# A change to a kernel

A Trainium2 kernel in Tile for eight cores. Each change is traced through the code before it is run; then its result is given, and at the end why.

## The inputs

From the reference program:

~~~python
kernel_name = 'mk_xattn_ffn_d2_seqx_r4_316195'
~~~

The reference program's inputs, by name, type and shape, before any split over the cores:

~~~text
x: bfloat16 [16, 112, 256]
ctx_1024: bfloat16 [16, 375, 256]
L0_xattn_Wq: bfloat16 [256, 256]
L0_xattn_bq: bfloat16 [256]
L0_xattn_Wk: bfloat16 [256, 256]
L0_xattn_bk: bfloat16 [256]
L0_xattn_Wv: bfloat16 [256, 256]
L0_xattn_bv: bfloat16 [256]
L0_xattn_Wo: bfloat16 [256, 256]
L0_xattn_bo: bfloat16 [256]
L0_ffn_classifier_weight: bfloat16 [40, 256]
L0_ffn_e_score_correction_bias: bfloat16 [40]
L0_ffn_gate_up_proj: bfloat16 [40, 256, 256]
L0_ffn_down_proj: bfloat16 [32, 256, 128]
L1_xattn_Wq: bfloat16 [256, 256]
L1_xattn_bq: bfloat16 [256]
L1_xattn_Wk: bfloat16 [256, 256]
L1_xattn_bk: bfloat16 [256]
L1_xattn_Wv: bfloat16 [256, 256]
L1_xattn_bv: bfloat16 [256]
L1_xattn_Wp: bfloat16 [256, 256]
L1_xattn_bp: bfloat16 [256]
L1_ffn_w_gate: bfloat16 [704, 256]
L1_ffn_w_up: bfloat16 [704, 256]
L1_ffn_w_down: bfloat16 [256, 704]
~~~

## The kernel

This version passes the check below.

~~~python
from concourse import bass, mybir
AF = mybir.ActivationFunctionType
OP = mybir.AluOpType
AX = mybir.AxisListType
BF = mybir.dt.bfloat16
F16 = mybir.dt.float16
F32 = mybir.dt.float32
F32R = mybir.dt.float32r
I32 = mybir.dt.int32
NT = 112
H = 256
NC = 384
NE = 32
FF = 704
MAGIC = 4194304.0
TIE = 1.0 + 2.0 ** -21
SHIFT = (2.0, 16.0)
def input_shard_spec():
    s = ("core_a", "core_b", "hbm")
    return {"x": (s, None, None), "ctx_1024": (s, None, None)}
def kernel(tc, ins, outs):
    nc = tc.nc
    V, S, G, T = nc.vector, nc.scalar, nc.gpsimd, nc.tensor
    out = outs[0]
    with (
        tc.sbuf_pool(name="cst", bufs=1) as cst,
        tc.sbuf_pool(name="wk", bufs=2) as wk,
        tc.sbuf_pool(name="wk3", bufs=2) as wk3,
        tc.tile_pool(name="ps_s", bufs=2, space=bass.MemoryType.PSUM) as ps_s,
        tc.tile_pool(name="ps_o", bufs=1, space=bass.MemoryType.PSUM) as ps_o,
        tc.tile_pool(name="ps_g", bufs=3, space=bass.MemoryType.PSUM) as ps_g,
        tc.tile_pool(name="ps_w", bufs=1, space=bass.MemoryType.PSUM) as ps_w,
        tc.tile_pool(name="ps_a", bufs=1, space=bass.MemoryType.PSUM) as ps_a,
    ):
        def ps(pool, dt=F32):
            n = 512 if dt in (F32, F32R) else 1024
            return pool.tile([128, n], dt, tag="t", name="ps")
        onesf = cst.tile([128, 128], F32, name="onesf")
        G.memset(onesf[:], 1.0)
        identf = cst.tile([128, 128], F32, name="identf")
        G.affine_select(out=identf[:], in_=onesf[:], compare_op=OP.is_equal, fill=0.0, base=0,
                        pattern=[[-1, 128]], channel_multiplier=1)
        ident = cst.tile([128, 128], F16, name="ident")
        V.tensor_copy(out=ident[:], in_=identf[:])
        identb = cst.tile([128, 128], BF, name="identb")
        V.tensor_copy(out=identb[:], in_=identf[:])
        mhalf = cst.tile([128, 1], F32, name="mhalf")
        V.memset(mhalf[:], -0.5)
        ma = cst.tile([128, 1], F32, name="ma")
        mb = cst.tile([128, 1], F32, name="mb")
        cmask = cst.tile([128, 1], F32, name="cmask")
        G.affine_select(out=ma[:], in_=onesf[:, 0:1], compare_op=OP.is_ge, fill=0.0, base=111,
                        pattern=[[0, 1]], channel_multiplier=-1)
        G.affine_select(out=mb[:], in_=onesf[:, 0:1], compare_op=OP.is_ge, fill=0.0, base=-121,
                        pattern=[[0, 1]], channel_multiplier=1)
        V.tensor_tensor(out=cmask[:], in0=ma[:], in1=mb[:], op=OP.add)
        pidx = cst.tile([128, 1], I32, name="pidx")
        G.iota(pidx[:], pattern=[[0, 1]], base=0, channel_multiplier=1)
        pand = cst.tile([128, 1], I32, name="pand")
        V.tensor_single_scalar(out=pand[:], in_=pidx[:], scalar=16, op=OP.bitwise_and)
        pf = cst.tile([128, 1], F32, name="pf")
        V.tensor_copy(out=pf[:], in_=pand[:])
        qmask = cst.tile([128, 2, 2], F32, name="qmask")
        for L, sc in ((0, 0.25), (1, -0.25)):
            V.tensor_scalar(out=qmask[:, L, 1:2], in0=pf[:], scalar1=sc / 16.0, scalar2=None, op0=OP.mult)
            V.tensor_scalar(out=qmask[:, L, 0:1], in0=pf[:], scalar1=-sc / 16.0, scalar2=sc, op0=OP.mult, op1=OP.add)
        selc = cst.tile([128, 32], F32, name="selc")
        G.tensor_tensor(out=selc[:], in0=identf[:, 0:32], in1=identf[:, 32:64], op=OP.add)
        sel = cst.tile([128, 32], F16, name="sel")
        G.tensor_copy(out=sel[:], in_=selc[:])
        x_in = []
        for b in range(2):
            t = cst.tile([NT, H], BF, name=f"xin{b}")
            nc.scalar.dma_start(out=t[:], in_=ins["x"][b])
            x_in.append(t)
        ctxT = cst.tile([128, 2, 2, NC], BF, name="ctxT")
        def ld_ctx(b):
            c = ins["ctx_1024"][b]
            nc.sync.dma_start_transpose(out=ctxT[:, :, b, 0:368], in_=c[0:368, :])
            nc.sync.dma_start_transpose(out=ctxT[:, :, b, 368:384], in_=c[359:375, :])
        wqT, wkT, woT = {}, {}, {}
        wvT = cst.tile([128, 2, 512], BF, name="wvT")
        def ld_w(dst, name):
            nc.sync.dma_start_transpose(out=dst, in_=ins[name][:, :])
        for L in range(2):
            wqT[L] = cst.tile([128, 2, H], BF, name=f"wqT{L}")
            wkT[L] = cst.tile([128, 2, H], BF, name=f"wkT{L}")
            woT[L] = cst.tile([128, 2, H], BF, name=f"woT{L}")
        p0, p1 = "L0_xattn_", "L1_xattn_"
        wnat = {}
        for n in (p0 + "Wk", p0 + "Wq", p0 + "Wv", p1 + "Wv", p0 + "Wo"):
            t = cst.tile([128, 2, H], BF, name="n_" + n)
            nc.scalar.dma_start(out=t[:], in_=ins[n].rearrange("(a p) h -> p a h", p=128))
            wnat[n] = t
        ld_ctx(0)
        ld_ctx(1)
        wcn = cst.tile([40, H], BF, name="wcn")
        nc.scalar.dma_start(out=wcn[:], in_=ins["L0_ffn_classifier_weight"][:, :])
        wcT = cst.tile([128, 2, 40], BF, name="wcT")
        bcol = cst.tile([128, 4, 2], BF, name="bcol")
        bqc = cst.tile([128, 4, 2], F32, name="bqc")
        bob = cst.tile([NT, 2, H], BF, name="bob")
        bof = [cst.tile([NT, H], F32, name=f"bof{L}") for L in range(2)]
        ebias = cst.tile([NT, 40], BF, name="ebias")
        def ld_bias():
            for i, n in enumerate((p0 + "bq", p0 + "bv", p1 + "bq", p1 + "bv")):
                G.dma_start(out=bcol[:, i, :], in_=ins[n].rearrange("(m p) -> p m", p=128))
            for i, n in enumerate((p0 + "bo", p1 + "bp")):
                G.dma_start(out=bob[:, i, :],
                                    in_=ins[n].rearrange("(o h) -> o h", o=1).broadcast_to([NT, H]))
            G.dma_start(
                out=ebias[:],
                in_=ins["L0_ffn_e_score_correction_bias"].rearrange("(o h) -> o h", o=1).broadcast_to([NT, 40]),
            )
            V.tensor_copy(out=bqc[:], in_=bcol[:])
        def out_bias(L, pool):
            p = ps(pool)
            for m in range(2):
                T.matmul(p[:NT, :H], bcol[:, 2 * L + 1, m:m + 1].broadcast_to([128, NT]), woT[L][:, m, :],
                         start=m == 0, stop=m == 1)
            V.tensor_tensor(out=bof[L][:], in0=p[:NT, :H], in1=bob[:, L, :], op=OP.add)
        fw = cst.tile([128, 4608], BF, name="fw")
        fw_g = fw[:, 0:1536].rearrange("p (a h) -> p a h", a=6)
        fw_u = fw[:, 1536:3072].rearrange("p (a h) -> p a h", a=6)
        fw_d = fw[:, 3072:4608].rearrange("p (a h) -> p a h", a=2)
        def ld_ffn():
            G.memset(fw_d[:, :, FF:768], 0.0)
            for t, n in ((fw_g, "L1_ffn_w_gate"), (fw_u, "L1_ffn_w_up")):
                G.memset(t[:, 5, :], 0.0)
                w = ins[n]
                nc.sync.dma_start(out=t[:, 0:5, :], in_=w[0:640, :].rearrange("(a p) h -> p a h", p=128))
                nc.sync.dma_start(out=t[0:64, 5, :], in_=w[640:704, :])
            nc.sync.dma_start(out=fw_d[:, :, 0:FF], in_=ins["L1_ffn_w_down"].rearrange("(a p) h -> p a h", p=128))
        gu = ins["L0_ffn_gate_up_proj"].rearrange("e i h -> (e i) h")
        dn = ins["L0_ffn_down_proj"].rearrange("e h i -> (e h) i")
        wgu, wdn = [], []
        for g in range(8):
            t = cst.tile([128, 2, 1024], BF, name=f"wgu{g}")
            nc.sync.dma_start_transpose(out=t[:], in_=gu[g * 1024:(g + 1) * 1024, :])
            wgu.append(t)
            t = cst.tile([128, 1, 1024], BF, name=f"wdn{g}")
            nc.sync.dma_start_transpose(out=t[:], in_=dn[g * 1024:(g + 1) * 1024, :])
            wdn.append(t)
            if g == 1:
                ld_w(wkT[1][:], p1 + "Wk")
                ld_w(wqT[1][:], p1 + "Wq")
                ld_w(woT[1][:], p1 + "Wp")
            if g == 3:
                ld_ffn()
        kT = {}
        vt = {}
        e_t = {}
        for L in range(2):
            for b in range(2):
                kT[L, b] = cst.tile([128, 2, NC], F32R if L == 0 else F16, name=f"kT{L}{b}")
        for b in range(2):
            v = cst.tile([128, 3, 32, 17], F16, name=f"v{b}")
            G.memset(v[:, 0:2, :, 16:17], 1.0)
            G.tensor_copy(out=v[:, 2, :, 16], in_=cmask[:].broadcast_to([128, 32]))
            vt[b] = v
        for b in range(2):
            t = cst.tile([128, 2, 12 * 224 + 16], BF, name=f"e{b}")
            G.memset(t[:, :, 12 * 224:], 0.0)
            e_t[b] = t
        whl = [cst.tile([NT, 128], F16, name=f"whl{b}") for b in range(2)]
        for b in range(2):
            V.memset(whl[b][:, 64:128], 0.0)
        def layernorm(x, sx, hl):
            st = wk.tile([NT, 6], F32, name="st" + sx, bufs=1)
            mv = wk.tile([NT, 2], F32, name="mv" + sx, bufs=1)
            rs = wk.tile([NT, 2], F32, name="rs" + sx, bufs=1)
            V.bn_stats(out=st[:], in_=x[:])
            V.bn_aggr(out=mv[:], in_=st[:])
            V.tensor_scalar(out=rs[:, 0:1], in0=mv[:, 1:2], scalar1=1e-5, scalar2=None, op0=OP.add)
            G.tensor_tensor(out=rs[:, 1:2], in0=rs[:, 0:1], in1=mhalf[:NT, :], op=OP.pow)
            xn = wk.tile([NT, H], F32, name="xn" + sx, bufs=1)
            xh = wk.tile([NT, 2, H], F16, name="xh" + sx, bufs=1)
            def norm(o):
                V.tensor_scalar(out=o, in0=x[:], scalar1=mv[:, 0:1], scalar2=rs[:, 1:2],
                                op0=OP.subtract, op1=OP.mult)
            if hl:
                norm(xh[:, 0, :])
            norm(xn[:])
            if hl:
                V.tensor_tensor(out=xh[:, 1, :], in0=xn[:], in1=xh[:, 0, :], op=OP.subtract)
            return xn, xh
        def transposed(src, pool, dt=F16, nb=4, dst=None):
            p = ps(pool, dt)
            for i in range(nb):
                T.transpose(p[:, i * NT:(i + 1) * NT], src[:, i * 128:(i + 1) * 128],
                            (ident if dt == F16 else identb)[:NT, :NT])
            V.tensor_copy(out=dst[:, 0:nb * NT], in_=p[:, 0:nb * NT])
        def pe_w(name, dst, eng):
            p = ps(ps_g, BF)
            pv = p[:, 0:512].rearrange("p (k r) -> p k r", k=2)
            for k in range(2):
                for a in range(2):
                    T.transpose(pv[:, k, a * 128:(a + 1) * 128], wnat[name][:, a, k * 128:(k + 1) * 128], identb[:])
            eng(out=dst, in_=pv)
        def pe_wc():
            p = ps(ps_w, BF)
            for k in range(2):
                T.transpose(p[:, k * 40:(k + 1) * 40], wcn[:, k * 128:(k + 1) * 128], identb[:40, :40])
            V.tensor_copy(out=wcT[:].rearrange("p k e -> p (k e)"), in_=p[:, 0:80])
        def kv_proj(L, b, pool):
            for m in range(2):
                p = ps(pool)
                for k in range(2):
                    T.matmul(p[:, :NC], wkT[L][:, k, m * 128:(m + 1) * 128], ctxT[:, k, b, :],
                             start=k == 0, stop=k == 1)
                S.copy(out=kT[L, b][:, m, :], in_=p[:, :NC])
                yield
        def v_proj(b, pool):
            for blk in range(3):
                p = ps(pool)
                for k in range(2):
                    T.matmul(p[:], ctxT[:, k, b, blk * 128:(blk + 1) * 128], wvT[:, k, :],
                             start=k == 0, stop=k == 1)
                src = p[:].rearrange("p (h d) -> p h d", d=16)
                if blk == 2:
                    S.activation(out=vt[b][:, blk, :, 0:16], in_=src, func=AF.Copy, scale=cmask[:])
                else:
                    V.tensor_copy(out=vt[b][:, blk, :, 0:16], in_=src)
                yield
        def attention(L, b, x, x_new, pool, pool_o):
            xn, xh = layernorm(x, f"a{b}", True)
            yield
            xb = wk.tile([NT, H], F32, name="xb")
            G.tensor_tensor(out=xb[:], in0=x[:], in1=bof[L][:], op=OP.add)
            xT = wk.tile([128, 4 * NT], F16, name="xT")
            transposed(xh[:].rearrange("p a h -> p (a h)"), pool, dst=xT)
            qp = wk.tile([128, 2, 2, NT], F32R if L == 0 else F16, name=f"qp{L}")
            pq = ps(pool)
            for m in range(2):
                o = pq[:, m * NT:(m + 1) * NT]
                for i in range(4):
                    T.matmul(o, wqT[L][:, i % 2, m * 128:(m + 1) * 128], xT[:, i * NT:(i + 1) * NT],
                             start=i == 0, stop=i == 3)
            for m in range(2):
                V.scalar_tensor_tensor(
                    out=qp[:, m], in0=pq[:, m * NT:(m + 1) * NT].unsqueeze(1).broadcast_to([128, 2, NT]),
                    scalar=bqc[:, 2 * L, m:m + 1], in1=qmask[:, L, :].unsqueeze(2).broadcast_to([128, 2, NT]),
                    op0=OP.add, op1=OP.mult)
            yield
            e = e_t[b][:].bitcast(F16) if L == 0 else e_t[b][:]
            ev = [e[:, m, 0:12 * 224].rearrange("p (j k c) -> p j k c", j=4, k=3) for m in range(2)]
            po = ps(pool_o)
            for jp in (1, 0):
                js = (2 * jp, 2 * jp + 1)
                for combo in (((0, 0), (0, 1)), ((1, 0), (1, 1)), ((0, 2), (1, 2))):
                    sp = {j: ps(pool) for j in js}
                    for i, (m, k) in enumerate(combo):
                        for j in js:
                            T.matmul(sp[j][:, i * 224:(i + 1) * 224],
                                     kT[L, b][32 * j:32 * j + 32, m, k * 128:(k + 1) * 128],
                                     qp[32 * j:32 * j + 32, m].rearrange("p a c -> p (a c)"),
                                     start=True, stop=True, tile_position=(32 * j, 0))
                    for j in js:
                        m0, k0 = combo[0]
                        if m0 == combo[1][0]:
                            dst = ev[m0][:, j, 0:2, :]
                        else:
                            c0 = (j * 3 + 2) * 224
                            dst = e[:, :, c0:c0 + 224]
                        S.activation(out=dst, in_=sp[j][:, 0:448].rearrange("p (k c) -> p k c", c=224),
                                     func=AF.Exp, bias=-SHIFT[L])
                for m in range(2):
                    for h in range(4 * jp, 4 * jp + 4):
                        j, par = h // 2, h % 2
                        hd = m * 8 + h
                        for k in range(3):
                            off = (j * 3 + k) * 224 + par * NT
                            T.matmul(po[:, hd * 17:(hd + 1) * 17], e[:, m, off:off + 128],
                                     vt[b][:, k, L * 16 + hd, :], start=k == 0, stop=k == 2)
                yield
            pov = po[:NT, 0:272].rearrange("p (h d) -> p h d", d=17)
            rz = wk.tile([NT, 16], F32, name="rz")
            V.reciprocal(out=rz[:], in_=pov[:, :, 16])
            on = wk.tile([NT, H], F32, name="on")
            oh = wk.tile([NT, 2, H], F16, name="oh")
            V.tensor_tensor(out=on[:].rearrange("p (h d) -> p h d", d=16), in0=pov[:, :, 0:16],
                            in1=rz[:].unsqueeze(2).broadcast_to([NT, 16, 16]), op=OP.mult)
            S.copy(out=oh[:, 0, :], in_=on[:])
            V.tensor_tensor(out=oh[:, 1, :], in0=on[:], in1=oh[:, 0, :], op=OP.subtract)
            oT = wk.tile([128, 4 * NT], F16, name="oT")
            transposed(oh[:].rearrange("p a h -> p (a h)"), pool, dst=oT)
            pw = ps(pool)
            for i in range(4):
                T.matmul(pw[:NT, :H], oT[:, i * NT:(i + 1) * NT], woT[L][:, i % 2, :], start=i == 0, stop=i == 3)
            V.tensor_tensor(out=x_new[:], in0=pw[:NT, :H], in1=xb[:], op=OP.add)
            yield
        anchors = []
        def moe(b, x, x_new):
            xn, xh = layernorm(x, "m", True)
            xT = wk.tile([128, 4 * NT], F16, name="mxT")
            transposed(xh[:].rearrange("p a h -> p (a h)"), ps_w, dst=xT)
            pl = ps(ps_w)
            for i in range(4):
                T.matmul(pl[:NT, :40], xT[:, i * NT:(i + 1) * NT], wcT[:, i % 2, :], start=i == 0, stop=i == 3)
            lg = wk.tile([NT, 40], F32, name="lg")
            V.tensor_copy(out=lg[:], in_=pl[:NT, 0:40])
            sm = wk.tile([NT, 8], F32, name="sm")
            V.tensor_reduce(out=sm[:, 0:1], in_=lg[:], axis=AX.X, op=OP.max, negate=True)
            ex = wk.tile([NT, 40], F32, name="ex")
            S.activation(out=ex[:], in_=lg[:], func=AF.Exp, bias=sm[:, 0:1], accum_out=sm[:, 1:2])
            V.reciprocal(out=sm[:, 2:3], in_=sm[:, 1:2])
            bs = wk.tile([NT, 40], F32, name="bs")
            V.scalar_tensor_tensor(out=bs[:], in0=ex[:], scalar=sm[:, 2:3], in1=ebias[:], op0=OP.mult, op1=OP.add)
            m8 = wk.tile([NT, 8], F32, name="m8")
            V.max(out=m8[:], in_=bs[:])
            V.memset(m8[:, 6:8], -3e38)
            mr = wk.tile([NT, 40], F32, name="mr")
            V.match_replace(out=mr[:], in_to_replace=m8[:], in_values=bs[:], imm_value=-1e30)
            V.tensor_tensor(out=mr[:], in0=mr[:], in1=bs[:], op=OP.is_lt)
            V.tensor_scalar(out=ex[:], in0=ex[:], scalar1=sm[:, 2:3], scalar2=1.25, op0=OP.mult, op1=OP.mult)
            w = wk.tile([NT, 40], F32, name="w")
            V.tensor_tensor(out=w[:], in0=ex[:], in1=mr[:], op=OP.mult)
            V.tensor_copy(out=whl[b][:, 0:32], in_=w[:, 0:32])
            V.tensor_tensor(out=whl[b][:, 32:64], in0=w[:, 0:32], in1=whl[b][:, 0:32], op=OP.subtract)
            V.tensor_reduce(out=sm[:, 3:4], in_=w[:, 32:40], axis=AX.X, op=OP.add)
            V.tensor_scalar(out=sm[:, 3:4], in0=sm[:, 3:4], scalar1=2.0, scalar2=None, op0=OP.mult)
            pt = ps(ps_w, F16)
            T.transpose(pt[:, :NT], whl[b][:], ident[:NT, :NT])
            wT = wk.tile([128, NT], F16, name="wT")
            V.tensor_copy(out=wT[:], in_=pt[:, :NT])
            base = wk.tile([NT, H], F32, name="base")
            V.scalar_tensor_tensor(out=base[:], in0=xn[:], scalar=sm[:, 3:4], in1=x[:], op0=OP.mult, op1=OP.add)
            yield
            acc = ps(ps_a)
            pend = None
            def down(g, hh, hl):
                for e in range(4):
                    for i, t in enumerate((hh, hl)):
                        T.matmul(acc[:NT, :H], t[:, e * NT:(e + 1) * NT], wdn[g][:, 0, e * 256:(e + 1) * 256],
                                 start=g == 0 and e == 0 and i == 0, stop=g == 7 and e == 3 and i == 1)
            for g in range(8):
                pg, pu, pw = ps(ps_g), ps(ps_g), ps(ps_w)
                for u, p in ((0, pg), (1, pu)):
                    for e in range(4):
                        c = e * 256 + u * 128
                        for i in range(4):
                            T.matmul(p[:, e * NT:(e + 1) * NT], wgu[g][:, i % 2, c:c + 128],
                                     xT[:, i * NT:(i + 1) * NT], start=i == 0, stop=i == 3)
                for e in range(4):
                    T.matmul(pw[:, e * NT:(e + 1) * NT], sel[:, g * 4 + e:g * 4 + e + 1].broadcast_to([128, 128]), wT[:], start=True, stop=True)
                n = 4 * NT
                sg = wk3.tile([128, n], F32, name="sg")
                S.activation(out=sg[:], in_=pg[:, :n], func=AF.Tanh, scale=0.5)
                t0 = wk3.tile([128, n], F32, name="t0")
                V.scalar_tensor_tensor(out=t0[:], in0=sg[:], scalar=1.0, in1=pg[:, :n], op0=OP.add, op1=OP.mult)
                V.tensor_tensor(out=t0[:], in0=t0[:], in1=pu[:, :n], op=OP.mult)
                h = wk3.tile([128, n], F32, name="h")
                hi = V.tensor_tensor(out=h[:], in0=t0[:], in1=pw[:, :n], op=OP.mult)
                if b == 0:
                    anchors.append(hi)
                hh = wk3.tile([128, n], F16, name="hh")
                S.copy(out=hh[:], in_=h[:])
                hl = wk3.tile([128, n], F16, name="hl")
                G.tensor_tensor(out=hl[:], in0=h[:], in1=hh[:], op=OP.subtract)
                if pend:
                    down(*pend)
                pend = (g, hh, hl)
                yield
            down(*pend)
            V.tensor_tensor(out=x_new[:], in0=acc[:NT, :H], in1=base[:], op=OP.add)
            yield
        def fq(src, dst, P, nb, pool, M, sx):
            n = nb * 16
            def b3(t):
                return t.rearrange("p (a c) -> p a c", c=16)
            am = pool.tile([P, nb], F32, name="fq_am" + sx)
            V.tensor_reduce(out=am[:], in_=b3(src), axis=AX.X, op=OP.max, apply_absolute_value=True)
            sc = pool.tile([P, nb], F32, name="fq_sc" + sx)
            V.tensor_scalar(out=sc[:], in0=am[:], scalar1=TIE / 6.0, scalar2=1e-12, op0=OP.mult, op1=OP.max)
            iv = pool.tile([P, nb], F32, name="fq_iv" + sx)
            V.reciprocal(out=iv[:], in_=sc[:])
            y = pool.tile([P, n], F32, name="fq_y" + sx)
            M.tensor_tensor(out=b3(y[:]), in0=b3(src), in1=iv[:].unsqueeze(2).broadcast_to([P, nb, 16]), op=OP.mult)
            u = pool.tile([P, n], F32, name="fq_u" + sx)
            S.activation(out=u[:], in_=y[:], func=AF.Abs, scale=MAGIC)
            V.scalar_tensor_tensor(out=y[:], in0=u[:], scalar=1.25 * MAGIC, in1=y[:], op0=OP.max, op1=OP.add)
            V.scalar_tensor_tensor(out=y[:], in0=u[:], scalar=1.25 * MAGIC, in1=y[:], op0=OP.max, op1=OP.subtract)
            V.tensor_scalar(out=sc[:], in0=am[:], scalar1=-1.0 / 6.0, scalar2=-1e-12, op0=OP.mult, op1=OP.min)
            M.tensor_tensor(out=b3(dst), in0=b3(y[:]), in1=sc[:].unsqueeze(2).broadcast_to([P, nb, 16]), op=OP.mult)
        fgT = cst.tile([128, 2, 768], F16, name="fgT")
        fuT = cst.tile([128, 2, 768], F16, name="fuT")
        fdT = cst.tile([128, 6, H], BF, name="fdT")
        def ffn_weights():
            at = iter(anchors)
            for t, dT in ((fw_g, fgT), (fw_u, fuT)):
                q = t.bitcast(F16)
                for a in range(0, 6, 2):
                    with tc.issue_after(next(at).ins):
                        fq(t[:, a:a + 2, :].rearrange("p a h -> p (a h)"),
                           q[:, a:a + 2, :].rearrange("p a h -> p (a h)"), 128, 32, wk, G, "w")
                    for i in (a, a + 1):
                        nc.sync.dma_start_transpose(out=dT[:, :, i * 128:(i + 1) * 128], in_=q[:, i, :])
            q = fw_d
            for a in range(2):
                with tc.issue_after(next(at).ins):
                    for c in range(2):
                        fq(fw_d[:, a, c * 352:(c + 1) * 352], q[:, a, c * 352:(c + 1) * 352], 128, 22, wk, G, "w")
                nc.sync.dma_start_transpose(out=fdT[:, :, a * 128:(a + 1) * 128], in_=q[:, a, :])
        mine = cst.tile([NT, 2, H], BF, name="mine")
        def ffn(b, x, pools):
            xn, _ = layernorm(x, "f", False)
            xq = wk.tile([NT, H], F16, name="xq")
            fq(xn[:], xq[:], NT, 16, wk, V, "f")
            xT = wk.tile([128, 2 * NT], F16, name="fxT")
            transposed(xq[:], ps_s, nb=2, dst=xT)
            yield
            hq = wk.tile([NT, 768], BF, name="hq")
            V.memset(hq[:, FF:768], 0.0)
            for c in range(2):
                pp = []
                for wT_ in (fgT, fuT):
                    p = ps(pools[c])
                    for k in range(2):
                        T.matmul(p[:NT, :352], xT[:, k * NT:(k + 1) * NT], wT_[:, k, c * 352:(c + 1) * 352],
                                 start=k == 0, stop=k == 1)
                    pp.append(p)
                sg = wk.tile([NT, 352], F32, name="fsg")
                S.activation(out=sg[:], in_=pp[0][:NT, :352], func=AF.Tanh, scale=0.5)
                h = wk.tile([NT, 352], F32, name="fh")
                V.scalar_tensor_tensor(out=sg[:], in0=sg[:], scalar=1.0, in1=pp[0][:NT, :352],
                                       op0=OP.add, op1=OP.mult)
                V.scalar_tensor_tensor(out=h[:], in0=sg[:], scalar=0.5, in1=pp[1][:NT, :352],
                                       op0=OP.mult, op1=OP.mult)
                fq(h[:], hq[:, c * 352:(c + 1) * 352], NT, 22, wk, V, "f")
            yield
            hT = wk.tile([128, 6 * NT], BF, name="hT")
            transposed(hq[:], ps_s, dt=BF, nb=6, dst=hT)
            pd = ps(ps_s)
            for k in range(6):
                T.matmul(pd[:NT, :H], hT[:, k * NT:(k + 1) * NT], fdT[:, k, :], start=k == 0, stop=k == 5)
            V.tensor_tensor(out=mine[:, b, :], in0=pd[:NT, :H], in1=x[:], op=OP.add)
            yield
        def run(*gens):
            gens = list(gens)
            while gens:
                for g in list(gens):
                    try:
                        next(g)
                    except StopIteration:
                        gens.remove(g)
        xs = {(i, b): cst.tile([NT, H], F32, name=f"x{i}{b}") for i in range(1, 4) for b in range(2)}
        a0 = [attention(0, 0, x_in[0], xs[1, 0], ps_g, ps_o), attention(0, 1, x_in[1], xs[1, 1], ps_s, ps_a)]
        for g in a0:
            next(g)
        ld_bias()
        pe_w(p0 + "Wk", wkT[0][:], V.tensor_copy)
        pe_w(p0 + "Wq", wqT[0][:], S.copy)
        run(kv_proj(0, 0, ps_g))
        pe_w(p0 + "Wv", wvT[:, :, 0:256], V.tensor_copy)
        pe_w(p1 + "Wv", wvT[:, :, 256:512], S.copy)
        run(v_proj(0, ps_s))
        pe_w(p0 + "Wo", woT[0][:], V.tensor_copy)
        run(kv_proj(0, 1, ps_s))
        out_bias(0, ps_w)
        run(a0[0])
        run(v_proj(1, ps_s))
        run(a0[1])
        pe_wc()
        run(kv_proj(1, 0, ps_w), kv_proj(1, 1, ps_w))
        out_bias(1, ps_w)
        run(moe(0, xs[1, 0], xs[2, 0]))
        run(attention(1, 0, xs[2, 0], xs[3, 0], ps_s, ps_o))
        run(moe(1, xs[1, 1], xs[2, 1]))
        ffn_weights()
        run(ffn(0, xs[3, 0], (ps_s, ps_s)))
        run(attention(1, 1, xs[2, 1], xs[3, 1], ps_s, ps_o))
        run(ffn(1, xs[3, 1], (ps_s, ps_g)))
        every = fw[:NT, 0:4096].rearrange("p (r f) -> p r f", r=8)
        with tc.collective(replica_groups=[list(range(8))], shared_outs=[every], sems=1) as cc:
            (recv,) = cc.sems
            cc.remote_dma_broadcast_einops(every, mine[:].rearrange("p a h -> p (a h)"), remote_sem=recv,
                                           repeat="R p f -> S p R f")
            cc.wait_inc(recv, 16, acquire=[every])
        ov = out.rearrange("(r b) t h -> t r b h", b=2)
        ev = every.rearrange("p r (b h) -> p r b h", b=2)
        nc.sync.dma_start(out=ov, in_=ev)
~~~

## The check

Each version is built for the chip and then run in the instruction-level simulator with its race detector on. The run must end, and the outputs must be finite and agree with the reference within bounds. A version can fail by a data race, a semaphore race, a deadlock, NaN or inf, wrong values, a read of memory that it has not written, or a refusal by the build. The simulator fills memory that was never written with NaN and refuses most reads of bytes that still belong to an earlier tile. Tile gives a tile its slot at its first write; tiles of one tag take their slots in the order in which the code first writes them, while other ready work may be reordered; a deadlock over slots is found when the kernel is built. The race detector takes semaphore waits and drains, with what follows from them, as order. Queue order serves between TensorE's matmuls and transposes, except in the row-tile case below; on another engine it does not order a compute instruction's write after an earlier compute instruction's read, whatever the distance. It also counts as data races, when nothing orders them, two engines on one PSUM bank and 32-partition quadrant, reads included; two matmuls from different row tiles of one tiling mode into one bank and quadrant; and two Pool instructions in which different Q7 cores both read or both write the same 16 partitions, the cores being counted from each operand's start partition. A wait on an engine's compute instruction covers its earlier compute instructions. Most reads of SBUF or PSUM bytes last written under another tensor's name are refused, padding included.

## Change 1, to the kernel above

~~~diff
--- before.py
+++ after.py
@@ -17,7 +17,8 @@
 SHIFT = (2.0, 16.0)
 def input_shard_spec():
     s = ("core_a", "core_b", "hbm")
-    return {"x": (s, None, None), "ctx_1024": (s, None, None)}
+    return {"x": (s, None, None), "ctx_1024": (s, None, None),
+            "L1_ffn_w_gate": (s, None), "L1_ffn_w_up": (s, None), "L1_ffn_w_down": (s, None)}
 def kernel(tc, ins, outs):
     nc = tc.nc
     V, S, G, T = nc.vector, nc.scalar, nc.gpsimd, nc.tensor
@@ -62,7 +63,7 @@
         V.tensor_copy(out=pf[:], in_=pand[:])
         qmask = cst.tile([128, 2, 2], F32, name="qmask")
         for L, sc in ((0, 0.25), (1, -0.25)):
-            V.tensor_scalar(out=qmask[:, L, 1:2], in0=pf[:], scalar1=sc / 16.0, scalar2=None, op0=OP.mult)
+            last_const = V.tensor_scalar(out=qmask[:, L, 1:2], in0=pf[:], scalar1=sc / 16.0, scalar2=None, op0=OP.mult)
             V.tensor_scalar(out=qmask[:, L, 0:1], in0=pf[:], scalar1=-sc / 16.0, scalar2=sc, op0=OP.mult, op1=OP.add)
         selc = cst.tile([128, 32], F32, name="selc")
         G.tensor_tensor(out=selc[:], in0=identf[:, 0:32], in1=identf[:, 32:64], op=OP.add)
@@ -97,6 +98,14 @@
         wcn = cst.tile([40, H], BF, name="wcn")
         nc.scalar.dma_start(out=wcn[:], in_=ins["L0_ffn_classifier_weight"][:, :])
         wcT = cst.tile([128, 2, 40], BF, name="wcT")
+        fw_n = cst.tile([88, 2, H], BF, name="fw_n")
+        fw_d = cst.tile([128, 176], BF, name="fw_d")
+        def ld_ffn():
+            nc.scalar.dma_start(out=fw_n[:, 0, :], in_=ins["L1_ffn_w_gate"][:, :])
+            nc.scalar.dma_start(out=fw_n[:, 1, :], in_=ins["L1_ffn_w_up"][:, :])
+            for q in range(4):
+                nc.scalar.dma_start(out=fw_d[q * 32:(q + 1) * 32, :], in_=ins["L1_ffn_w_down"][:, q * 176:(q + 1) * 176])
+        ld_ffn()
         bcol = cst.tile([128, 4, 2], BF, name="bcol")
         bqc = cst.tile([128, 4, 2], F32, name="bqc")
         bob = cst.tile([NT, 2, H], BF, name="bob")
@@ -104,7 +113,7 @@
         ebias = cst.tile([NT, 40], BF, name="ebias")
         def ld_bias():
             for i, n in enumerate((p0 + "bq", p0 + "bv", p1 + "bq", p1 + "bv")):
-                G.dma_start(out=bcol[:, i, :], in_=ins[n].rearrange("(m p) -> p m", p=128))
+                (nc.scalar if i == 0 else G).dma_start(out=bcol[:, i, :], in_=ins[n].rearrange("(m p) -> p m", p=128))
             for i, n in enumerate((p0 + "bo", p1 + "bp")):
                 G.dma_start(out=bob[:, i, :],
                                     in_=ins[n].rearrange("(o h) -> o h", o=1).broadcast_to([NT, H]))
@@ -119,18 +128,6 @@
                 T.matmul(p[:NT, :H], bcol[:, 2 * L + 1, m:m + 1].broadcast_to([128, NT]), woT[L][:, m, :],
                          start=m == 0, stop=m == 1)
             V.tensor_tensor(out=bof[L][:], in0=p[:NT, :H], in1=bob[:, L, :], op=OP.add)
-        fw = cst.tile([128, 4608], BF, name="fw")
-        fw_g = fw[:, 0:1536].rearrange("p (a h) -> p a h", a=6)
-        fw_u = fw[:, 1536:3072].rearrange("p (a h) -> p a h", a=6)
-        fw_d = fw[:, 3072:4608].rearrange("p (a h) -> p a h", a=2)
-        def ld_ffn():
-            G.memset(fw_d[:, :, FF:768], 0.0)
-            for t, n in ((fw_g, "L1_ffn_w_gate"), (fw_u, "L1_ffn_w_up")):
-                G.memset(t[:, 5, :], 0.0)
-                w = ins[n]
-                nc.sync.dma_start(out=t[:, 0:5, :], in_=w[0:640, :].rearrange("(a p) h -> p a h", p=128))
-                nc.sync.dma_start(out=t[0:64, 5, :], in_=w[640:704, :])
-            nc.sync.dma_start(out=fw_d[:, :, 0:FF], in_=ins["L1_ffn_w_down"].rearrange("(a p) h -> p a h", p=128))
         gu = ins["L0_ffn_gate_up_proj"].rearrange("e i h -> (e i) h")
         dn = ins["L0_ffn_down_proj"].rearrange("e h i -> (e h) i")
         wgu, wdn = [], []
@@ -145,8 +142,6 @@
                 ld_w(wkT[1][:], p1 + "Wk")
                 ld_w(wqT[1][:], p1 + "Wq")
                 ld_w(woT[1][:], p1 + "Wp")
-            if g == 3:
-                ld_ffn()
         kT = {}
         vt = {}
         e_t = {}
@@ -155,8 +150,8 @@
                 kT[L, b] = cst.tile([128, 2, NC], F32R if L == 0 else F16, name=f"kT{L}{b}")
         for b in range(2):
             v = cst.tile([128, 3, 32, 17], F16, name=f"v{b}")
-            G.memset(v[:, 0:2, :, 16:17], 1.0)
-            G.tensor_copy(out=v[:, 2, :, 16], in_=cmask[:].broadcast_to([128, 32]))
+            V.memset(v[:, 0:2, :, 16:17], 1.0)
+            V.tensor_copy(out=v[:, 2, :, 16], in_=cmask[:].broadcast_to([128, 32]))
             vt[b] = v
         for b in range(2):
             t = cst.tile([128, 2, 12 * 224 + 16], BF, name=f"e{b}")
@@ -245,9 +240,18 @@
             e = e_t[b][:].bitcast(F16) if L == 0 else e_t[b][:]
             ev = [e[:, m, 0:12 * 224].rearrange("p (j k c) -> p j k c", j=4, k=3) for m in range(2)]
             po = ps(pool_o)
+            def av(jp):
+                for m in range(2):
+                    for h in range(4 * jp, 4 * jp + 4):
+                        j, par = h // 2, h % 2
+                        hd = m * 8 + h
+                        for k in range(3):
+                            off = (j * 3 + k) * 224 + par * NT
+                            T.matmul(po[:, hd * 17:(hd + 1) * 17], e[:, m, off:off + 128],
+                                     vt[b][:, k, L * 16 + hd, :], start=k == 0, stop=k == 2)
             for jp in (1, 0):
                 js = (2 * jp, 2 * jp + 1)
-                for combo in (((0, 0), (0, 1)), ((1, 0), (1, 1)), ((0, 2), (1, 2))):
+                for ci, combo in enumerate((((0, 0), (0, 1)), ((1, 0), (1, 1)), ((0, 2), (1, 2)))):
                     sp = {j: ps(pool) for j in js}
                     for i, (m, k) in enumerate(combo):
                         for j in js:
@@ -264,15 +268,10 @@
                             dst = e[:, :, c0:c0 + 224]
                         S.activation(out=dst, in_=sp[j][:, 0:448].rearrange("p (k c) -> p k c", c=224),
                                      func=AF.Exp, bias=-SHIFT[L])
-                for m in range(2):
-                    for h in range(4 * jp, 4 * jp + 4):
-                        j, par = h // 2, h % 2
-                        hd = m * 8 + h
-                        for k in range(3):
-                            off = (j * 3 + k) * 224 + par * NT
-                            T.matmul(po[:, hd * 17:(hd + 1) * 17], e[:, m, off:off + 128],
-                                     vt[b][:, k, L * 16 + hd, :], start=k == 0, stop=k == 2)
-                yield
+                    if jp == 0 and ci == 1:
+                        av(1)
+            av(0)
+            yield
             pov = po[:NT, 0:272].rearrange("p (h d) -> p h d", d=17)
             rz = wk.tile([NT, 16], F32, name="rz")
             V.reciprocal(out=rz[:], in_=pov[:, :, 16])
@@ -291,40 +290,41 @@
             yield
         anchors = []
         def moe(b, x, x_new):
-            xn, xh = layernorm(x, "m", True)
-            xT = wk.tile([128, 4 * NT], F16, name="mxT")
-            transposed(xh[:].rearrange("p a h -> p (a h)"), ps_w, dst=xT)
-            pl = ps(ps_w)
-            for i in range(4):
-                T.matmul(pl[:NT, :40], xT[:, i * NT:(i + 1) * NT], wcT[:, i % 2, :], start=i == 0, stop=i == 3)
-            lg = wk.tile([NT, 40], F32, name="lg")
-            V.tensor_copy(out=lg[:], in_=pl[:NT, 0:40])
-            sm = wk.tile([NT, 8], F32, name="sm")
-            V.tensor_reduce(out=sm[:, 0:1], in_=lg[:], axis=AX.X, op=OP.max, negate=True)
-            ex = wk.tile([NT, 40], F32, name="ex")
-            S.activation(out=ex[:], in_=lg[:], func=AF.Exp, bias=sm[:, 0:1], accum_out=sm[:, 1:2])
-            V.reciprocal(out=sm[:, 2:3], in_=sm[:, 1:2])
-            bs = wk.tile([NT, 40], F32, name="bs")
-            V.scalar_tensor_tensor(out=bs[:], in0=ex[:], scalar=sm[:, 2:3], in1=ebias[:], op0=OP.mult, op1=OP.add)
-            m8 = wk.tile([NT, 8], F32, name="m8")
-            V.max(out=m8[:], in_=bs[:])
-            V.memset(m8[:, 6:8], -3e38)
-            mr = wk.tile([NT, 40], F32, name="mr")
-            V.match_replace(out=mr[:], in_to_replace=m8[:], in_values=bs[:], imm_value=-1e30)
-            V.tensor_tensor(out=mr[:], in0=mr[:], in1=bs[:], op=OP.is_lt)
-            V.tensor_scalar(out=ex[:], in0=ex[:], scalar1=sm[:, 2:3], scalar2=1.25, op0=OP.mult, op1=OP.mult)
-            w = wk.tile([NT, 40], F32, name="w")
-            V.tensor_tensor(out=w[:], in0=ex[:], in1=mr[:], op=OP.mult)
-            V.tensor_copy(out=whl[b][:, 0:32], in_=w[:, 0:32])
-            V.tensor_tensor(out=whl[b][:, 32:64], in0=w[:, 0:32], in1=whl[b][:, 0:32], op=OP.subtract)
-            V.tensor_reduce(out=sm[:, 3:4], in_=w[:, 32:40], axis=AX.X, op=OP.add)
-            V.tensor_scalar(out=sm[:, 3:4], in0=sm[:, 3:4], scalar1=2.0, scalar2=None, op0=OP.mult)
-            pt = ps(ps_w, F16)
-            T.transpose(pt[:, :NT], whl[b][:], ident[:NT, :NT])
-            wT = wk.tile([128, NT], F16, name="wT")
-            V.tensor_copy(out=wT[:], in_=pt[:, :NT])
-            base = wk.tile([NT, H], F32, name="base")
-            V.scalar_tensor_tensor(out=base[:], in0=xn[:], scalar=sm[:, 3:4], in1=x[:], op0=OP.mult, op1=OP.add)
+            with tc.high_priority():
+                xn, xh = layernorm(x, "m", True)
+                xT = wk.tile([128, 4 * NT], F16, name="mxT")
+                transposed(xh[:].rearrange("p a h -> p (a h)"), ps_w, dst=xT)
+                pl = ps(ps_w)
+                for i in range(4):
+                    T.matmul(pl[:NT, :40], xT[:, i * NT:(i + 1) * NT], wcT[:, i % 2, :], start=i == 0, stop=i == 3)
+                lg = wk.tile([NT, 40], F32, name="lg")
+                V.tensor_copy(out=lg[:], in_=pl[:NT, 0:40])
+                sm = wk.tile([NT, 8], F32, name="sm")
+                V.tensor_reduce(out=sm[:, 0:1], in_=lg[:], axis=AX.X, op=OP.max, negate=True)
+                ex = wk.tile([NT, 40], F32, name="ex")
+                S.activation(out=ex[:], in_=lg[:], func=AF.Exp, bias=sm[:, 0:1], accum_out=sm[:, 1:2])
+                V.reciprocal(out=sm[:, 2:3], in_=sm[:, 1:2])
+                bs = wk.tile([NT, 40], F32, name="bs")
+                V.scalar_tensor_tensor(out=bs[:], in0=ex[:], scalar=sm[:, 2:3], in1=ebias[:], op0=OP.mult, op1=OP.add)
+                m8 = wk.tile([NT, 8], F32, name="m8")
+                V.max(out=m8[:], in_=bs[:])
+                V.memset(m8[:, 6:8], -3e38)
+                mr = wk.tile([NT, 40], F32, name="mr")
+                V.match_replace(out=mr[:], in_to_replace=m8[:], in_values=bs[:], imm_value=-1e30)
+                V.tensor_tensor(out=mr[:], in0=mr[:], in1=bs[:], op=OP.is_lt)
+                V.tensor_scalar(out=ex[:], in0=ex[:], scalar1=sm[:, 2:3], scalar2=1.25, op0=OP.mult, op1=OP.mult)
+                w = wk.tile([NT, 40], F32, name="w")
+                V.tensor_tensor(out=w[:], in0=ex[:], in1=mr[:], op=OP.mult)
+                V.tensor_copy(out=whl[b][:, 0:32], in_=w[:, 0:32])
+                V.tensor_tensor(out=whl[b][:, 32:64], in0=w[:, 0:32], in1=whl[b][:, 0:32], op=OP.subtract)
+                V.tensor_reduce(out=sm[:, 3:4], in_=w[:, 32:40], axis=AX.X, op=OP.add)
+                V.tensor_scalar(out=sm[:, 3:4], in0=sm[:, 3:4], scalar1=2.0, scalar2=None, op0=OP.mult)
+                pt = ps(ps_w, F16)
+                T.transpose(pt[:, :NT], whl[b][:], ident[:NT, :NT])
+                wT = wk.tile([128, NT], F16, name="wT")
+                V.tensor_copy(out=wT[:], in_=pt[:, :NT])
+                base = wk.tile([NT, H], F32, name="base")
+                V.scalar_tensor_tensor(out=base[:], in0=xn[:], scalar=sm[:, 3:4], in1=x[:], op0=OP.mult, op1=OP.add)
             yield
             acc = ps(ps_a)
             pend = None
@@ -382,25 +382,36 @@
             V.scalar_tensor_tensor(out=y[:], in0=u[:], scalar=1.25 * MAGIC, in1=y[:], op0=OP.max, op1=OP.subtract)
             V.tensor_scalar(out=sc[:], in0=am[:], scalar1=-1.0 / 6.0, scalar2=-1e-12, op0=OP.mult, op1=OP.min)
             M.tensor_tensor(out=b3(dst), in0=b3(y[:]), in1=sc[:].unsqueeze(2).broadcast_to([P, nb, 16]), op=OP.mult)
-        fgT = cst.tile([128, 2, 768], F16, name="fgT")
-        fuT = cst.tile([128, 2, 768], F16, name="fuT")
-        fdT = cst.tile([128, 6, H], BF, name="fdT")
+        wmine = cst.tile([128, 544], BF, name="wmine")
+        wall = cst.tile([128, 8, 544], BF, name="wall")
+        fT = [wall[:, :, u * 176:(u + 1) * 176].bitcast(F16).rearrange("p r (k c) -> p k r c", k=2) for u in range(2)]
+        fdT = wall[:, :, 352:544].rearrange("p r (c h) -> p c r h", c=6)
         def ffn_weights():
-            at = iter(anchors)
-            for t, dT in ((fw_g, fgT), (fw_u, fuT)):
-                q = t.bitcast(F16)
-                for a in range(0, 6, 2):
-                    with tc.issue_after(next(at).ins):
-                        fq(t[:, a:a + 2, :].rearrange("p a h -> p (a h)"),
-                           q[:, a:a + 2, :].rearrange("p a h -> p (a h)"), 128, 32, wk, G, "w")
-                    for i in (a, a + 1):
-                        nc.sync.dma_start_transpose(out=dT[:, :, i * 128:(i + 1) * 128], in_=q[:, i, :])
-            q = fw_d
-            for a in range(2):
-                with tc.issue_after(next(at).ins):
-                    for c in range(2):
-                        fq(fw_d[:, a, c * 352:(c + 1) * 352], q[:, a, c * 352:(c + 1) * 352], 128, 22, wk, G, "w")
-                nc.sync.dma_start_transpose(out=fdT[:, :, a * 128:(a + 1) * 128], in_=q[:, a, :])
+            qn = cst.tile([88, 2, H], F16, name="qn")
+            fq(fw_n[:].rearrange("p a h -> p (a h)"), qn[:].rearrange("p a h -> p (a h)"), 88, 32, wk, G, "w")
+            qd = cst.tile([128, 176], BF, name="qd")
+            fq(fw_d[:], qd[:], 128, 11, wk, G, "w")
+            dn_ = cst.tile([32, 768], BF, name="qdn")
+            G.memset(dn_[:, FF:768], 0.0)
+            for q in range(4):
+                (V.tensor_copy if q % 2 else G.tensor_copy)(out=dn_[:, q * 176:(q + 1) * 176],
+                                                            in_=qd[q * 32:(q + 1) * 32, :])
+            p = ps(ps_w, F16)
+            for u in range(2):
+                for k in range(2):
+                    c = (u * 2 + k) * 88
+                    T.transpose(p[:, c:c + 88], qn[:, u, k * 128:(k + 1) * 128], ident[:88, :88])
+            V.tensor_copy(out=wmine[:, 0:352].bitcast(F16), in_=p[:, 0:352])
+            p = ps(ps_w, BF)
+            for c in range(6):
+                T.transpose(p[:, c * 32:(c + 1) * 32], dn_[:, c * 128:(c + 1) * 128], identb[:32, :32])
+            V.tensor_copy(out=wmine[:, 352:544], in_=p[:, 0:192])
+        def ffn_gather():
+            G.tensor_copy(out=wall[:, 0, 0:1], in_=wdn[7][:, 0, 0:1])
+            with tc.collective(replica_groups=[list(range(8))], shared_outs=[wall[:]], sems=1) as cc:
+                (recv,) = cc.sems
+                cc.remote_dma_broadcast_einops(wall[:], wmine[:], remote_sem=recv, repeat="R p f -> S p R f")
+                cc.wait_inc(recv, 16, acquire=[wall[:]])
         mine = cst.tile([NT, 2, H], BF, name="mine")
         def ffn(b, x, pools):
             xn, _ = layernorm(x, "f", False)
@@ -413,10 +424,10 @@
             V.memset(hq[:, FF:768], 0.0)
             for c in range(2):
                 pp = []
-                for wT_ in (fgT, fuT):
+                for wT_ in fT:
                     p = ps(pools[c])
                     for k in range(2):
-                        T.matmul(p[:NT, :352], xT[:, k * NT:(k + 1) * NT], wT_[:, k, c * 352:(c + 1) * 352],
+                        T.matmul(p[:NT, :352], xT[:, k * NT:(k + 1) * NT], wT_[:, k, c * 4:(c + 1) * 4, :],
                                  start=k == 0, stop=k == 1)
                     pp.append(p)
                 sg = wk.tile([NT, 352], F32, name="fsg")
@@ -445,8 +456,9 @@
                         gens.remove(g)
         xs = {(i, b): cst.tile([NT, H], F32, name=f"x{i}{b}") for i in range(1, 4) for b in range(2)}
         a0 = [attention(0, 0, x_in[0], xs[1, 0], ps_g, ps_o), attention(0, 1, x_in[1], xs[1, 1], ps_s, ps_a)]
-        for g in a0:
-            next(g)
+        with tc.issue_after(last_const.ins):
+            for g in a0:
+                next(g)
         ld_bias()
         pe_w(p0 + "Wk", wkT[0][:], V.tensor_copy)
         pe_w(p0 + "Wq", wqT[0][:], S.copy)
@@ -456,6 +468,7 @@
         run(v_proj(0, ps_s))
         pe_w(p0 + "Wo", woT[0][:], V.tensor_copy)
         run(kv_proj(0, 1, ps_s))
+        ffn_weights()
         out_bias(0, ps_w)
         run(a0[0])
         run(v_proj(1, ps_s))
@@ -463,14 +476,15 @@
         pe_wc()
         run(kv_proj(1, 0, ps_w), kv_proj(1, 1, ps_w))
         out_bias(1, ps_w)
+        ffn_gather()
         run(moe(0, xs[1, 0], xs[2, 0]))
         run(attention(1, 0, xs[2, 0], xs[3, 0], ps_s, ps_o))
         run(moe(1, xs[1, 1], xs[2, 1]))
-        ffn_weights()
         run(ffn(0, xs[3, 0], (ps_s, ps_s)))
         run(attention(1, 1, xs[2, 1], xs[3, 1], ps_s, ps_o))
         run(ffn(1, xs[3, 1], (ps_s, ps_g)))
-        every = fw[:NT, 0:4096].rearrange("p (r f) -> p r f", r=8)
+        every_t = cst.tile([NT, 8, 2 * H], BF, name="every")
+        every = every_t[:]
         with tc.collective(replica_groups=[list(range(8))], shared_outs=[every], sems=1) as cc:
             (recv,) = cc.sems
             cc.remote_dma_broadcast_einops(every, mine[:].rearrange("p a h -> p (a h)"), remote_sem=recv,
~~~

### Trace

1. Inventory, in diff order.
- `input_shard_spec`: gate, up and down of L1 become sharded on dim 0, giving [88,256], [88,256] and [32,704] per core.
- `last_const` names the V op for `qmask[:, 1, 1:2]`.
- New `fw_n` [88,2,256] and `fw_d` [128,176] are loaded on the scalar queue; one `bcol` load moves there; the old `fw` and its loads go.
- The ones and cmask columns of `vt` move from G to V.
- `attention`: AV matmuls become `av(jp)`. `av(1)` comes after jp=0, ci=1, and `av(0)` at the end; one yield is lost.
- The `moe` head goes under `tc.high_priority()`.
- `fgT`, `fuT`, `fdT` become views of `wall` [128,8,544]; `wmine`, `qn`, `qd`, `qdn` are new, with two `ps_w` tiles.
- `ffn_gather` is a second collective. The FFN reads 3-D moving views. `every_t` is a new tile. `ffn_weights` moves early.

2. Shards. 704/8=88 and 256/8=32. The four `fw_d` loads put columns 0:176, 176:352, 352:528 and 528:704 on partitions 0, 32, 64 and 96. Each piece is 11 blocks of 16, so `fq(fw_d[:], qd[:], 128, 11, ...)` cuts at the same block edges as 22 blocks per half did. `fq(fw_n..., 88, 32)` covers 512 elements, 16 blocks per row of each matrix. The grouping is unchanged.

3. Does the packing survive the gather? Transposes write `c = (u*2+k)*88`: 0, 88, 176, 264, ending at 352. `fT[u]` slices u*176..+176 and splits `(k c)` with c=88, so (u,k) lands at (u*2+k)*88. Rank r holds gate rows 88r..88r+87. `c*4:(c+1)*4` takes ranks 0-3 for columns 0:352 and ranks 4-7 for 352:704. Down: chunk c goes to 352+32c, the last ending at 544; `"p r (c h) -> p c r h"` gives output column 32r+h. `fdT[:, k, :]` is [128,8,32], 256 columns. The values match, and the rank order is the one that dim 0 of `x` and `out` already follow.

4. Matmul operands: the moving view is [128,4,88] and the output is [112,352]. Counts agree at 352, within 512 per bank. Partition comes from dim 0 and two free dims remain, so the instruction can hold it. Whether the builder compares shapes and not counts is not printed; a small residue.

5. Is any byte unwritten? `dn_` gets 4×176=704 columns plus the memset 704:768, all on 32 partitions. `wmine` gets 0:352 and 352:544 on 128 partitions. `wall` receives 8×544 from eight senders. `hq` keeps its zero pad. `every_t` is fully received before the output DMA. F16 and BF transposes into PSUM have even runs (88, 32) starting on 4-byte boundaries (176-byte and 64-byte steps), the form in which the Trainium skill's "PSUM — Partial Sum Buffer" has each element at its own address.

6. Pool copies across partitions: q=0 and q=2 read `qd[0:32]` and `qd[64:96]`, writing partitions 0:32. Counted from the operand start, cores 0 and 1 read partitions 64-95, which cores 4 and 5 read in ordinary Pool ops. The earlier neighbour, the last `fq` multiply, writes `qd`, so the copy must wait on it, and that wait covers earlier Pool work. The later neighbour `xb` reads `bof[0]`. `out_bias(0, ps_w)` needs the single `ps_w` slot, which frees only after the V copy of the `dn_` transposes; those waited for both Pool copies. So `xb` is ordered. The one-column `wall` copy waits for `wdn[7]` and is coded far later. The 6 MiB of expert weights ahead of it makes it unlikely to be scheduled directly behind q=2. Whether anything else keeps the two from overlapping is not shown.

7. `wall` before remote writes: `G.tensor_copy(out=wall[:, 0, 0:1], in_=wdn[7]...)` is a local write, then `shared_outs=[wall[:]]`. Peers may write only once this core is ready, so the write is ordered before theirs. It also holds the gather behind the last sync-queue DMA transpose; the old FFN DMA transposes are gone. FFN reads follow `cc.wait_inc(recv, 16, acquire=[wall[:]])`.

8. Second collective: each block takes its own `cc.sems`. `every_t` has no local writer, so its slot comes with the collective itself; nothing else ever held those bytes in a bufs=1 pool. `wmine` and `mine` are separate sources and neither is rewritten. How semaphores are allocated is not printed.

9. Attention reorder. First trip jp=1 writes e blocks j=2,3 (6..11). `av(1)` reads offsets from 6×224 up to 11×224+112+128=2704, the tile's end, whose last 16 columns are memset. All blocks 6..11 are written before it in code. While it runs, jp=0 exps write blocks 0..5, disjoint. `av(0)` ends at 5×224+240, 16 columns into block 6, already written. Each 17-column group in `po` opens and closes before the next, with start at k==0, so clearing the bank's bits costs no open group. `sp` uses other banks.

10. Slots. `ps_w` (bufs=1): F16 tile, copied out; BF tile, copied out; then `out_bias`. No tile is needed while the next is requested. In `moe`, high priority does not change first-write order, and each head tile is drained before the next. `issue_after(last_const.ins)` ties layernorm V ops behind an op with no dependence on them; no cycle.

11. Moved `vt` writes: `cmask` is written by V before, SBUF to SBUF, and V may write F16. Legal.

12. Space in bytes per partition, padded to 32. Constants before weights: 24672 (including `fw_n` 1024, `fw_d` 352). Expert weights 49152 gives 73824. kT 9216, v 6528, e 21632, whl 512 gives 111712. wmine 1088, wall 8704, qn 1024, qd 352, qdn 1536, mine 1024, xs 6144, every 8192 gives 139776. `wk` single: 4×2144=8576. `wk` double: (7616+3008+4480+3104+6656)×2=49728. `wk3` 14336. Total 212416 against 208 KiB = 212992: 576 bytes spare. It fits, tightly; constants held by the builder would come out of the 576.

13. Weighing. No certain fault appears. The riskiest new access is the read of `wall` in the FFN, closed by `cc.wait_inc(recv, 16, acquire=[wall[:]])`. Residual risks, in the order they would be met: a build refusal over the 576-byte margin or the 3-D moving view, then the Pool core overlap of step 6. The forecast is a pass.

Verdict before the run: it passes the check (chance of passing: 77 in 100).

### Result

The version passed the check.

## Why change 1 passed

A near version read memory that it had not written, or went out of bounds:

~~~text
concourse.bass_interp.WorkerFailure: Worker process crashed during simulation: 1 (exit code 1), 2 (exit code 1), 3 (exit code 1), 4 (exit code 1), 5 (exit code 1), 6 (exit code 1), 7 (exit code 1), 8 (exit code 1)
Worker 1 raised ValueError: qd_356: access pattern [[704, 32], [1, 704]] at element offset 0, with 2-byte elements, spans bytes [0, 1408) of each partition, counted from the tensor's first byte there, but the tensor's bytes there are [0, 352). On trn2 a run past the end does not wrap into the next partition: it lands on whatever is allocated after the tensor in the same one. Keep the access inside the tensor, or allocate one tensor that covers the whole range
[cut]
~~~

From that version to this one:

~~~diff
--- before.py
+++ after.py
@@ -104,5 +104,6 @@
             nc.scalar.dma_start(out=fw_n[:, 0, :], in_=ins["L1_ffn_w_gate"][:, :])
             nc.scalar.dma_start(out=fw_n[:, 1, :], in_=ins["L1_ffn_w_up"][:, :])
-            nc.scalar.dma_start(out=fw_d[:], in_=ins["L1_ffn_w_down"][:, :].flatten().rearrange("(p f) -> p f", p=128))
+            for q in range(4):
+                nc.scalar.dma_start(out=fw_d[q * 32:(q + 1) * 32, :], in_=ins["L1_ffn_w_down"][:, q * 176:(q + 1) * 176])
         ld_ffn()
         bcol = cst.tile([128, 4, 2], BF, name="bcol")
@@ -393,6 +394,7 @@
             dn_ = cst.tile([32, 768], BF, name="qdn")
             G.memset(dn_[:, FF:768], 0.0)
-            nc.scalar.dma_start(out=dn_[:, 0:FF].rearrange("p (q f) -> p q f", q=4),
-                                in_=qd[:].rearrange("(p q) f -> p q f", q=4))
+            for q in range(4):
+                (V.tensor_copy if q % 2 else G.tensor_copy)(out=dn_[:, q * 176:(q + 1) * 176],
+                                                            in_=qd[q * 32:(q + 1) * 32, :])
             p = ps(ps_w, F16)
             for u in range(2):
~~~

It holds because quarters of `w_down` move between partition groups only through dim 0. The near version folded partitions into a free dim with `qd[:].rearrange("(p q) f -> p q f", q=4)`. Its message shows `[[704, 32], [1, 704]]`: 1408 bytes per partition, where `qd` holds 352. That run does not reach the next partition; it runs past the row. The message and the Trainium skill's "SBUF — State Buffer" and DMA pages state this same rule.

Now each copy reads `qd[q * 32:(q + 1) * 32, :]`, 176 elements per partition, and writes `dn_[:, q * 176:(q + 1) * 176]`. The load had to change too. The flattened load put row p//4, quarter p%4 on partition p; the loop over `ins["L1_ffn_w_down"][:, q * 176:(q + 1) * 176]` puts quarter q of row r on partition 32q+r. The copies therefore rebuild all 32 rows: 4 × 176 = 704 columns, and `G.memset(dn_[:, FF:768], 0.0)` fills the other 64.

Keeping the flattened load with the new copies would keep every access inside its tensor but mix rows and quarters; not run.

On a chip. No chip run of this version is shown, and a pass in the simulator leaves that open.

The trace in hindsight. The forecast was right. Steps 2 and 5 carry it: 176-column quarters at partitions 0, 32, 64 and 96, and 704 plus 64 columns written. Neither says that the partition slices avoid a run past `qd`'s 352 bytes, the near version's fault.

Step 6 has one false phrase, "The earlier neighbour, the last `fq` multiply": in code order `G.memset(dn_[:, FF:768], 0.0)` stands between them. The wait on `qd` still covers the multiply.

Step 12 recounts to 212416 bytes, 576 spare before the builder's constants. The pass settles the doubts over space, the [128,4,88] moving view and, for the simulated schedule, the Pool overlap. Steps 7 and 8 leaned on unprinted collective behaviour.

To carry over. When a change regroups an SBUF tile across partitions, check that every access takes its partitions from dim 0 and that its free span fits the tensor's row. If the fold becomes partition slices, check that the load's row-to-partition map changes with it.
